# A change to a kernel

A Trainium2 kernel in raw Bass. Each change is traced through the code before it is run; then its result is given, and at the end why.

## The inputs

From the reference program:

~~~python
kernel_name = 'mk_perceiver_d1_seqx_r4_7b1e54'
~~~

The reference program's inputs, by name, type and shape:

~~~text
x: float32 [32, 32, 256]
ctx_1024: float32 [32, 257, 256]
mask_1x1xSxS2_ik1: int32 [1, 1, 32, 257]
L0_xattn_Wq: float32 [256, 256]
L0_xattn_bq: float32 [256]
L0_xattn_Wk: float32 [256, 256]
L0_xattn_bk: float32 [256]
L0_xattn_Wv: float32 [256, 256]
L0_xattn_bv: float32 [256]
L0_xattn_Wo: float32 [256, 256]
L0_xattn_bo: float32 [256]
L0_attn_W_Q: float32 [256, 256]
L0_attn_W_K: float32 [256, 256]
L0_attn_W_V: float32 [256, 256]
L0_attn_W_O: float32 [256, 256]
L0_ffn_router_w: float32 [256, 8]
L0_ffn_w0_kernel: float32 [8, 256, 1368]
L0_ffn_w1_kernel: float32 [8, 256, 1368]
L0_ffn_wo_kernel: float32 [8, 1368, 256]
~~~

## The kernel

This version passes the check below. Parts that the changes do not touch are left out, as marked.

~~~python
from contextlib import ExitStack
import concourse.bass as bass
from concourse import mybir
F32 = mybir.dt.float32
F32R = mybir.dt.float32r
I32 = mybir.dt.int32
ALU = mybir.AluOpType
ACT = mybir.ActivationFunctionType
X = mybir.AxisListType.X
P = 128
B, S, D = 32, 32, 256
SC = 257
NH, DH = 16, 16
KH = D // P
BT = P // S
TT = B // BT
HG = P // S
G = NH // HG
# ... lines 19 to 31 left out
def constants():
# ... lines 33 to 35 left out
    before = (p[:, None] < p[None, :])
    freq = np.float32(10000.0) ** (np.float32(-2.0) * np.arange(DH // 2, dtype=np.float32) / np.float32(DH))
    angle = (p % S).astype(np.float32)[:, None] * freq
    cos, sin = np.cos(angle), np.sin(angle)
    causal = np.where(np.arange(S)[None, :] <= (p % S)[:, None], 0.0, -1e30)
# ... lines 41 to 44 left out
    parts = [ident, before, np.repeat(cos, 2, 1), sin, -sin, np.tile(causal, (1, BT)), block, expert, first_slot, slot]
# ... lines 46 to 48 left out
def build(nc, x, ctx_in, mask, weights, xbq, xbk, xbv, xbo, router, w0, w1, wo, table, out):
    with ExitStack() as stack:
        program(nc, stack, x, ctx_in, mask, weights, xbq, xbk, xbv, xbo, router, w0, w1, wo, table, out)
def program(nc, stack, x, ctx_in, mask, weights, xbq, xbk, xbv, xbo, router, w0, w1, wo, table, out):
    def sb(name, shape, dt=F32, scope=stack):
        return scope.enter_context(nc.sbuf_tensor(name, shape, dt))
# ... lines 55 to 57 left out
    at = [0]
# ... lines 59 to 61 left out
    ident, before = column(P), column(P)
    cos16, sin8, nsin8 = column(DH), column(DH // 2), column(DH // 2)
    causal, block, expert_no, first_slot, slot_no = column(BT * S), column(HP), column(E), column(E), column(E * CAP)
# ... lines 65 to 69 left out
    stat_all = sb("stat_all", [P, TT, NH, 2])
# ... lines 71 to 83 left out
    mask_i = sb("mask_i", [P, SC], I32, early)
    mask_add = sb("mask_add", [P, SC], scope=early)
# ... lines 86 to 97 left out
    lastT_hi = sb("lastT_hi", [P, KH, B, S], F32R, prep)
    lastT_lo = sb("lastT_lo", [P, KH, B, S], F32R, prep)
# ... lines 100 to 103 left out
    KT = sb("KT", [P, 2, KH, SC + 1], scope=early)
    V = sb("V", [P, 4, 2, D], scope=early)
    Qb = sb("Qb", [P, 2, KH, HP, S], scope=early)
    Sc = sb("Sc", [P, 2, G, SC + 1], scope=early)
    Pr = sb("Pr", [P, 2, G, SC + 1], scope=early)
# ... lines 109 to 122 left out
    qTb = sb("qTb", [P, KH, BT, HP, S], scope=early)
    sc2 = sb("sc2", [P, G, BT, S], scope=early)
    pr2 = sb("pr2", [P, G, BT, S], scope=early)
    mx2, sum2, inv2 = (sb(n, [P, NH], scope=early) for n in ("mx2", "sum2", "inv2"))
    PTd = sb("PTd", [P, G, HG, BT, S], scope=early)
# ... lines 128 to 145 left out
    act = sb("act", [P, RH, SL])
    W2_hi, W2_lo = sb("W2_hi", [P, RW, D], F32R), sb("W2_lo", [P, RW, D], F32R)
    hid = sb("hid", [P, RH, SL])
    hid_hi, hid_lo = sb("hid_hi", [P, RW, SL], F32R), sb("hid_lo", [P, RW, SL], F32R)
    Y = sb("Y", [P, TT, 2, D])
    fin = sb("fin", [P, 4, D])
    bank = stack.enter_context(nc.psum_tensor("bank", [P, 8, 512], F32))
    bk = [bank[:, i, :] for i in range(8)]
    names = """const_in x_in bias_in bo_in last_in w_made w_hi w_lo router_in mask_in xbo_done
        ones_set maskb_set ln1_stats ln1_var ln1_rstd ln1_done
        first_made first_act first_dve
        ctx_turned ctx_hi ctx_lo k_made v_made k_ready kl_ready v_ready qb_ready s_made s_read
        p_ready sums_ready pt_made pt0_ready pt1_ready o_made o_read stats_moved
        a_inv a_last a_add a_norm a_oT_made a_oT_hi a_oT_lo a_wo_made a_x1
        b_bn b_mv b_var b_r b_y b_yT_made b_yT_hi b_yT_lo b_qk_made b_v_made b_cos b_sin b_rope b_v
        b_qkT_made b_kT b_qT b_s_made b_scaled b_max b_shift b_exp b_sum b_inv b_pn b_pT_made b_pT_act b_pT_dve
        b_oT_made b_oT_hi b_oT_lo b_wo_made b_x2
        c_bn c_mv c_var c_r c_y c_yT_made c_yT c_logits_made c_lg c_rounded c_kept r_dve r_shifted r_exp r_chosen r_pos_made r_slots r_first r_both r_disp
        r_x_made r_x_kept diag_zero
        split_act split_dve split_pool h_made gelu_done h_done hhi_done hlo_done y_made
        y_read_act y_read_dve ct_made ct_read comb_made fin_done out_done hi2 turns_ve turns_po""".split()
    sm = {n: stack.enter_context(nc.semaphore(n)) for n in names}
    w_in = [stack.enter_context(nc.semaphore(f"w_in{i}")) for i in range(8)]
    ctx_in_sem = [stack.enter_context(nc.semaphore(f"ctx_in{i}")) for i in range(4)]
    CH = [(0, 4), (4, 8), (8, HT)]
    raw_in = [stack.enter_context(nc.semaphore(f"raw_in{i}")) for i in range(len(CH))]
    def width(t):
        return min(P, HF - t * P)
    def product3(pe, dst, a_hi, a_lo, b_hi, b_lo, first, last):
        pe.matmul(dst, a_hi, b_lo, start=first, stop=False)
        pe.matmul(dst, a_lo, b_hi, start=False, stop=False)
        return pe.matmul(dst, a_hi, b_hi, start=False, stop=last)
    slots = [("bias", 0)] + [("w", i) for i in range(WF)] + [("lastT", 0), ("kl", 0)] + [("vl", c) for c in range(4)]
    slots += [("xT", c) for c in range(4)] + [("q", c) for c in range(4)]
    by_dve = [k in ("w", "xT", "lastT") for k, _ in slots]
    def free_slot(eng, n):
# ... lines 182 to 191 left out
    def exists(n, count):
        return not isinstance(n, int) or 0 <= n < count
    def beyond(n, least):
        return not isinstance(n, int) or n >= least
    def one(n):
        return slice(n, n + 1) if isinstance(n, int) else bass.ds(n, 1)
    def tile_of(array, t):
        return array[:, one(t), :].rearrange("p a n -> p (a n)")
# ... lines 200 to 203 left out
    def front(t):
        return bk[4] if isinstance(t, int) and t == TT - 1 else bk[6]
    def back(t):
        return front(t) if isinstance(t, int) and t >= TT - 2 else bk[7]
    def positions_at(k):
        return bk[(7, 4)[k]]
    def spare(t):
        at_ = SC + 1 if not isinstance(t, int) or t < TT - 2 else 2 * P if t == TT - 2 else 3 * P
        return bank[:, 0:G, at_:at_ + P]
    def values_of(t):
        return Vm[:, int(isinstance(t, int) and t == TT - 1)]
    BY_HEAD = (0, 1, 4, 5)
    BATCHES = [(0, TT - 2), (TT - 2, TT)]
    def late_weights(j, u):
        return {0: (3, 4), 1: (5, 6), 2: (7,)}.get(u, ()) if isinstance(j, int) and j == 0 else ()
    def pipeline(step):
        def run(eng):
            for j in range(3):
                step(j)
            with eng.Fori(3, TT - 1) as j:
# ... lines 224 to 230 left out
    block_ = stack.enter_context(nc.Block())
    @block_.sync
    def _(sp):
        def load_weight(i):
            if i in BY_HEAD:
                src = weights[i].rearrange("(r c x) n -> c r x n", r=HG, c=KH)
                for c in range(KH):
                    sp.dma_start(w_raw[:, i, c, :], src[c]).then_inc(w_in[i], 16)
            else:
                sp.dma_start(w_raw[:, i, :, :], weights[i].rearrange("(o p) n -> p o n", p=P)).then_inc(w_in[i], 16)
        sp.dma_start(tab[:, :], table).then_inc(sm["const_in"], 16)
        for i in range(WF):
            load_weight(i)
        sp.dma_start(last_raw[:, :], ctx_in[:, SC - 1, :]).then_inc(sm["last_in"], 16)
        for i, vec in enumerate((xbq, xbk, xbv)):
            if i < 2:
                src = vec.rearrange("(r c x) -> c r x", r=HG, c=KH)
                dst = bias_raw[KH * i:KH * i + KH, :].rearrange("c (r x) -> c r x", r=HG)
            else:
                src, dst = vec.rearrange("(k p) -> k p", p=P), bias_raw[KH * i:KH * i + KH, :]
            sp.dma_start(dst, src).then_inc(sm["bias_in"], 16)
        sp.dma_start(x_sb[:, :, :], x.rearrange("(j b) s d -> (b s) j d", b=BT)).then_inc(sm["x_in"], 16)
        sp.dma_start(bo_row[:, :], xbo.rearrange("(a n) -> a n", a=1).broadcast_to([P, D])).then_inc(sm["bo_in"], 16)
        for h in range(HG):
            sp.dma_start(mask_i[h * S:(h + 1) * S, :], mask[0, 0]).then_inc(sm["mask_in"], 16)
        def load_ctx(j, first):
            for u in range(4):
                b = 4 * j + u
                if not first:
                    sp.wait_ge(sm["ctx_turned"], b - 3)
                src = ctx_in[bass.ds(b, 1), 0:2 * P, :] if not isinstance(b, int) else ctx_in[b:b + 1, 0:2 * P, :]
                sp.dma_start(ctx_raw[:, u, :, :], src.rearrange("a (t p) d -> p (a t) d", p=P)).then_inc(ctx_in_sem[u], 16)
        load_ctx(0, True)
        for i in range(WF, 8):
            load_weight(i)
        sp.dma_start(router_sb[:, :, :], router.rearrange("(k p) e -> p k e", p=P)).then_inc(sm["router_in"], 16)
        with sp.Fori(1, TT) as j:
            load_ctx(j, False)
        def load_expert(e, first):
            for c, (t0, t1) in enumerate(CH):
                if not first:
                    for s in ("split_act", "split_dve", "split_pool"):
                        sp.wait_ge(sm[s], HT * (e - 1) + t1 + 1)
                a, z = t0 * P, min(t1 * P, HF)
                for n, w in enumerate((w0, w1)):
                    src = w[bass.ds(e, 1), :, a:z] if not first else w[e:e + 1, :, a:z]
                    sp.dma_start(raw01[:, n, :, a:z], src.rearrange("a (k p) n -> p (a k) n", p=P)).then_inc(raw_in[c], 16)
                full = z // P * P
                src = wo[bass.ds(e, 1), a:full, :] if not first else wo[e:e + 1, a:full, :]
                sp.dma_start(raw2[:, t0:full // P, :], src.rearrange("a (t p) n -> p (a t) n", p=P)).then_inc(raw_in[c], 16)
                if full < z:
                    src = wo[bass.ds(e, 1), full:z, :] if not first else wo[e:e + 1, full:z, :]
                    sp.dma_start(raw2[0:z - full, HT - 1, :], src.rearrange("a p n -> p (a n)")).then_inc(raw_in[c], 16)
        sp.wait_ge(sm["o_read"], B)
        sp.wait_ge(sm["stats_moved"], B)
        load_expert(0, True)
        with sp.Fori(1, E) as e:
            load_expert(e, False)
        sp.wait_ge(raw_in[0], 16 * RAW_DMAS[0] * E)
        sp.sem_inc(raw_in[0], 16 * RAW_DMAS[0])
        out_v = out.rearrange("(j b) s d -> (b s) j d", b=BT)
        for j in range(TT):
            sp.wait_ge(sm["fin_done"], j + 1)
            sp.dma_start(out_v[:, j, :], fin[:, j % 4, :]).then_inc(sm["out_done"], 16)
        sp.wait_ge(sm["out_done"], 16 * TT)
    @block_.tensor
    def _(pe):
        pe.wait_ge(sm["const_in"], 16)
        for n, (kind, i) in enumerate(slots):
# ... lines 300 to 304 left out
            elif kind == "w":
# ... lines 306 to 310 left out
            elif kind == "xT":
# ... lines 312 to 316 left out
            elif kind == "q":
# ... lines 318 to 324 left out
            elif kind == "lastT":
# ... lines 326 to 328 left out
            elif kind == "kl":
# ... lines 330 to 336 left out
            elif kind == "vl":
                for h in range(2):
                    b = (2 * i + h) * BT
                    for k in range(KH):
                        hi, lo = lastT_hi[:, k, b:b + BT, :], lastT_lo[:, k, b:b + BT, :]
# ... lines 342 to 346 left out
        def turn_ctx(b, r, landed):
# ... lines 348 to 350 left out
            if beyond(b, 4):
                pe.wait_ge(sm["pt1_ready"], b - 3)
            elif b > 0:
# ... lines 354 to 360 left out
        def keys(b, r):
            if not exists(b, B):
                return
            pe.wait_ge(sm["ctx_hi"], b + 1)
            pe.wait_ge(sm["ctx_lo"], b + 1)
            if beyond(b, 1):
                pe.wait_ge(sm["v_ready"], b)
            for t in range(KH):
                for k in range(KH):
                    last = product3(pe, bk[5][:, t * D:(t + 1) * D], WT_hi[:, 1, k, t * P:(t + 1) * P],
                                    WT_lo[:, 1, k, t * P:(t + 1) * P], ctxT_hi[:, r % 2, k, :],
                                    ctxT_lo[:, r % 2, k, :], k == 0, k == KH - 1)
            last.then_inc(sm["k_made"], 1)
# ... lines 374 to 383 left out
        def energies(b, r):
# ... lines 385 to 389 left out
            if beyond(b, 1):
                pe.wait_ge(sm["s_read"], 4 * b)
            if beyond(b, 2):
                pe.wait_ge(sm["pt0_ready"], b - 1)
            for c in range(KH):
                for g in range(G):
                    rows = slice(S * g, S * g + S)
                    last = pe.matmul(bk[g][64 * c:64 * c + 64, 0:SC], Qb[rows, r % 2, c, :, :], KT[rows, r % 2, c, 0:SC],
                                     start=True, stop=True)
            last.then_inc(sm["s_made"], 1)
        def turn_probs(b, r, t):
            if not exists(b, B):
                return
            if t == 0:
                pe.wait_ge(sm["p_ready"], 4 * b + 4)
                pe.wait_ge(sm["s_read"], 4 * min(b + 2, B) if isinstance(b, int) else 4 * b + 8)
                if beyond(b, 1):
                    pe.wait_ge(sm["pt0_ready"], b)
            else:
                turned = min(b + 4, B) if isinstance(b, int) else b + 4
                pe.wait_ge(sm["ctx_hi"], turned)
                pe.wait_ge(sm["ctx_lo"], turned)
                if isinstance(b, int) and b > B - 4:
                    pe.wait_ge(sm["pt1_ready"], b)
            for g in range(G):
                dst = spare(0)[:, g, :] if t == 0 else bk[4][:, g * P:(g + 1) * P]
                last = pe.transpose(dst, Pr[:, r % 2, g, t * P:(t + 1) * P], ident)
            last.then_inc(sm["pt_made"], 1)
        def outputs(b, r, t):
# ... lines 419 to 422 left out
            pe.wait_ge(sm["pt0_ready"], b + 1)
            pe.wait_ge(sm["pt1_ready"], b + 1)
            pe.wait_ge(sm["v_ready"], b + 1)
            if isinstance(b, int) and b == 0:
                pe.wait_ge(sm["w_lo"], 4)
            if beyond(b, 1):
                pe.wait_ge(sm["o_read"], b)
# ... lines 430 to 433 left out
            last.then_inc(sm["o_made"], 1)
# ... lines 435 to 443 left out
        def turn_cross(t):
# ... lines 445 to 447 left out
            if isinstance(t, int) and t == 0:
                pe.wait_ge(sm["w_lo"], 8 - WF)
            if isinstance(t, int) and t == TT - 1:
                pe.wait_ge(sm["pt1_ready"], B)
            elif beyond(t, 1):
# ... lines 453 to 487 left out
        def turn_qk(t):
            if not exists(t, TT):
                return
            pe.wait_ge(sm["b_rope"], t + 1)
            pe.wait_ge(sm["b_v"], t + 1)
            for i in range(4):
                last = pe.transpose(front(t)[:, i * P:(i + 1) * P], qk[:, i * P:(i + 1) * P], ident)
            last.then_inc(sm["b_qkT_made"], 1)
        def scores(t):
# ... lines 497 to 500 left out
            if isinstance(t, int) and t == TT - 2:
                pe.wait_ge(sm["pt0_ready"], B)
            for b in range(BT):
                for c in range(KH):
                    for g in range(G):
                        rows = slice(S * g, S * g + S)
                        last = pe.matmul(spare(t)[64 * c:64 * c + 64, g, b * S:(b + 1) * S], qTb[rows, c, b, :, :],
                                         kT[rows, c, b * S:(b + 1) * S], start=True, stop=True)
# ... lines 509 to 525 left out
        def self_outputs(t):
# ... lines 527 to 531 left out
            if back(t) is bk[7]:
                pe.wait_ge(sm["o_read"], BT * t + 2 * BT + 2)
                if beyond(t, 1):
                    pe.wait_ge(sm["c_lg"], t)
            for k in range(KH):
                for a in range(HP):
                    for q in range(BT):
                        h = NH // KH * k + HP * q + a
                        last = pe.matmul(back(t)[S * q:S * q + S, k * P:(k + 1) * P],
                                         values_of(t)[:, h // HP, 3 * DH * a:3 * DH * a + S], PTd[:, h // HG, h % HG, :, :],
# ... lines 542 to 552 left out
        def turn_router(t):
# ... lines 554 to 556 left out
            if back(t) is bk[7]:
                pe.wait_ge(sm["o_read"], B if isinstance(t, int) and t == TT - 3 else BT * t + 3 * BT - 1)
# ... lines 559 to 561 left out
        def logits(t):
            if not exists(t, TT):
                return
            pe.wait_ge(sm["c_yT"], t + 1)
            if back(t) is bk[7]:
                pe.wait_ge(sm["o_read"], min(BT * t + 3 * BT, B) if isinstance(t, int) else BT * t + 3 * BT)
            for k in range(KH):
                last = pe.matmul(back(t)[:, 0:E], yTf[:, k, :], router_sb[:, k, :], start=k == 0, stop=k == KH - 1)
            last.then_inc(sm["c_logits_made"], 1)
        turn_ctx(0, 0, 16)
        keys(0, 0)
        values(0, 0)
        turn_ctx(1, 1, 16)
        def step(j):
            for u in range(4):
                b = 4 * j + u
                energies(b, u)
                if u == 0:
                    project_self(j - 2, True)
                    project_out(j - 3)
                elif u == 1:
                    scores(j - 2)
                elif u == 2:
                    turn_cross(j - 1)
                elif u == 3:
# ... lines 587 to 598 stand in the diff
                elif u == 3:
# ... lines 600 to 609 stand in the diff
                    turn_weight(i)
        pipeline(step)(pe)
        pe.sem_inc(sm["h_made"], 1)
        def positions(k):
            t0, t1 = BATCHES[k]
            n = (t1 - t0) * E
            pe.wait_ge(sm["r_chosen"], k + 1)
            if k == 0:
                pe.wait_ge(sm["o_read"], B)
            at_ = positions_at(k)
# ... lines 620 to 639 left out
        y_, z = TT - 2, TT - 1
        after_self(y_ - 1, False)
        turn_probs(B - 1, (B - 1) % 4, 0)
        project_self(y_, True)
        project_out(y_ - 1)
        turn_probs(B - 1, (B - 1) % 4, 1)
        outputs(B - 2, (B - 2) % 4, y_ - 1)
        turn_qk(y_)
# ... lines 648 to 652 left out
        logits(y_ - 1)
# ... lines 654 to 657 left out
        turn_qk(z)
# ... lines 659 to 667 left out
        logits(y_)
# ... lines 669 to 672 left out
        logits(z)
# ... lines 674 to 684 left out
        def up(half_, n):
# ... lines 686 to 692 left out
            for i in range(2):
                for k in range(KH):
                    last = product3(pe, bk[3 * i + n % RH][0:w, 0:SL], W01_hi[:, n % RW, i, k, 0:w],
                                    W01_lo[:, n % RW, i, k, 0:w], XT_hi[:, k, one(e), :], XT_lo[:, k, one(e), :],
# ... lines 697 to 713 left out
        with pe.Fori(0, E // EQ) as half_:
# ... lines 715 to 726 left out
    def _(ac):
        for n, (kind, i) in enumerate(slots):
# ... lines 729 to 732 left out
            elif kind == "w":
                last = ac.activation(WT_hi[:, i, :, :], src.rearrange("p (k n) -> p k n", k=KH), ACT.Copy)
            elif kind == "xT":
                last = ac.activation(xnT_hi[:, :, i * D:(i + 1) * D], src.rearrange("p (k n) -> p k n", k=KH), ACT.Copy)
            elif kind == "q":
                t, n0 = i // 2, i % 2 * 512
                last = ac.activation(QT[:, t, n0:n0 + 512], src, ACT.Identity, bias=bq_col[:, t:t + 1])
            elif kind == "lastT":
                last = ac.activation(lastT_hi[:, :, :, :].rearrange("p k b s -> p (k b) s"),
                                     src[:, 0:KH * B].unsqueeze(2).broadcast_to([P, KH * B, S]), ACT.Copy)
            elif kind == "kl":
                for t in range(KH):
                    last = ac.activation(KLT[:, t, :], src[:, t * B:(t + 1) * B], ACT.Identity, bias=bk_col[:, t:t + 1])
            elif kind == "vl":
# ... lines 747 to 751 left out
        def split_ctx(b, r):
# ... lines 753 to 755 left out
            if beyond(b, 2):
                ac.wait_ge(sm["v_made"], b - 1)
            ac.activation(ctxT_hi[:, r % 2, :, :], halves(bk[4]), ACT.Copy).then_inc(sm["ctx_hi"], 1)
        def keep_keys(b, r):
# ... lines 760 to 762 left out
            if beyond(b, 2):
# ... lines 764 to 768 left out
        def keep_values(b, r):
            if not exists(b, B):
                return
            ac.wait_ge(sm["v_made"], b + 1)
            if beyond(b, 4):
                ac.wait_ge(sm["o_made"], b - 3)
            ac.activation(V[:, r % 4, :, :], bk[5].rearrange("p (t n) -> p t n", t=2), ACT.Copy)\
              .then_inc(sm["v_ready"], 1)
        def exps(b, r, gs):
            if not exists(b, B):
                return
            for g in gs:
                ac.wait_ge(sm["s_read"], 4 * b + g + 1)
                if g == 0 and beyond(b, 2):
                    ac.wait_ge(sm["pt_made"], 2 * b - 2)
                    ac.wait_ge(sm["stats_moved"], b - 1)
                ac.activation(Pr[:, r % 2, g, 0:SC], Sc[:, r % 2, g, 0:SC], ACT.Exp, bias=nmax[:, r % 2, g:g + 1],
                              scale=-1.0, accum_out=Pr[:, r % 2, g, SC:SC + 1]).then_inc(sm["p_ready"], 1)
        def keep_probs(b, r):
            if not exists(b, B):
                return
            ac.wait_ge(sm["pt_made"], 2 * b + 1)
            if beyond(b, 2):
                ac.wait_ge(sm["o_made"], b - 1)
            ac.activation(PT[:, r % 2, 0, :, :], spare(0), ACT.Copy)\
              .then_inc(sm["pt0_ready"], 1)
        def keep(t, made, dst, src, ready):
            if not exists(t, TT):
                return
            ac.wait_ge(sm[made], t + 1)
            if made == "b_v_made" and beyond(t, 1) and front(t) is bk[6]:
# ... lines 800 to 813 left out
        def split_norm(t):
            keep(t, "b_yT_made", yT_hi[:, :, :], halves(front(t)[:, 0:D]), "b_yT_hi")
# ... lines 816 to 821 left out
        def keep_logits(t):
            if exists(t, TT):
                keep(t, "c_logits_made", tile_of(lg, t), back(t)[:, 0:E], "c_lg")
        def self_exp(t):
# ... lines 826 to 828 left out
            if beyond(t, 1):
                ac.wait_ge(sm["b_pT_made"], t)
            ac.activation(pr2[:, :, :, :], sc2[:, :, :, :], ACT.Exp).then_inc(sm["b_exp"], 1)
        def spread_probs(t):
            if not exists(t, TT):
                return
            ac.wait_ge(sm["diag_zero"], 1)
            ac.wait_ge(sm["b_pT_made"], t + 1)
            if beyond(t, 1):
                ac.wait_ge(sm["b_oT_made"], t)
            for b in range(2):
                last = ac.activation(PTd[b * S:(b + 1) * S, :, :, b, :],
                                     spare(t)[b * S:(b + 1) * S].rearrange("p g (h s) -> p g h s", s=S), ACT.Copy)
            last.then_inc(sm["b_pT_act"], 1)
        split_ctx(0, 0)
        keep_keys(0, 0)
        keep_values(0, 0)
        split_ctx(1, 1)
# ... lines 847 to 876 stand in the diff
        def split(half_, n):
            if n >= NT:
                return
            e, t = EQ * half_ + n // HT, n % HT
            w = width(t)
            split_ready(ac, e, t)
            wait_freed(ac, "h_made", half_, n, RW)
            ac.activation(W01_hi[:, n % RW, :, :, 0:w].rearrange("p i k n -> p (i k) n"),
                          raw01[:, :, :, t * P:t * P + w].rearrange("p i k n -> p (i k) n"), ACT.Copy)\
              .then_inc(sm["split_act"], 1)
        def keep_expert(half_, q):
            ac.wait_ge(sm["y_made"], done(half_, HT * q + HT - 1))
            for g in range(2):
                dst = Y[q * CAP:(q + 1) * CAP, g::4, one(half_), :].rearrange("p h a n -> p (h a) n")
# ... lines 891 to 910 left out
        y_, z = TT - 2, TT - 1
        keep_probs(B - 1, (B - 1) % 4)
# ... lines 913 to 917 left out
        keep_logits(y_ - 1)
        split_norm(z)
        spread_probs(y_)
# ... lines 921 to 926 left out
        spread_probs(z)
# ... lines 928 to 930 left out
        keep_logits(y_)
# ... lines 932 to 934 left out
        keep_logits(z)
# ... lines 936 to 946 left out
        with ac.Fori(0, E // EQ) as half_:
# ... lines 948 to 963 left out
    def _(ve):
        ve.memset(ones[:, :], 1.0)
        ve.memset(half[:, :], -0.5).then_inc(sm["ones_set"], 1)
        def low(n, kind, i):
# ... lines 968 to 971 left out
            elif kind == "xT":
                hi, lo = xnT_hi[:, :, i * D:(i + 1) * D], xnT_lo[:, :, i * D:(i + 1) * D]
            if kind == "lastT":
                hi, lo = (z[:, :, :, :].rearrange("p k b s -> p (k b) s") for z in (lastT_hi, lastT_lo))
                src = src[:, 0:KH * B].unsqueeze(2).broadcast_to([P, KH * B, S])
# ... lines 977 to 1003 left out
        def split_ctx(b, r):
# ... lines 1005 to 1007 left out
            if beyond(b, 2):
# ... lines 1009 to 1011 left out
        def maxima(b, r, pair, t):
            if not exists(b, B):
                return
            ve.wait_ge(sm["s_made"], b + 1)
            if pair == 0 and r % 2 and exists(t, TT):
                ve.wait_ge(sm["b_s_made" if r == 1 else "b_pT_made"], t + 1)
            for q in range(2):
                g = 2 * pair + q
                if beyond(b, 2):
                    ve.wait_ge(sm["p_ready"], 4 * b - 7 + g)
                ve.sem_inc(sm["turns_ve"], 1)
                ve.tensor_tensor_reduce(Sc[:, r % 2, g, 0:SC], bk[g][:, 0:SC], mask_add[:, :], -0.25, 3e38,
                                        ALU.add, ALU.min, nmax[:, r % 2, g:g + 1]).then_inc(sm["s_read"], 1)
        def rows_of(array, b, r):
            t = b // BT if isinstance(b, int) else (b - r) // BT
            return array[r * S:(r + 1) * S, one(t)]
        def keep_outputs(b, r):
            if not exists(b, B):
                return
            ve.wait_ge(sm["o_made"], b + 1)
            rows = rows_of(O_all, b, r).rearrange("p a n -> p (a n)").rearrange("p (g h d) -> p g h d", g=G, h=HG)
            for h in range(HG):
# ... lines 1034 to 1050 stand in the diff
                ve.wait_ge(sm["o_made"], b - 1)
            ve.tensor_copy(PT[:, r % 2, 1, :, :], bk[4].rearrange("p (g n) -> p g n", g=G)).then_inc(sm["pt1_ready"], 1)
        def invert_sums(t):
            if not exists(t, TT):
                return
            ve.wait_ge(sm["stats_moved"], BT * t + BT)
            if beyond(t, 1):
                ve.wait_ge(sm["a_norm"], t)
            ve.sem_inc(sm["turns_ve"], 1)
            ve.reciprocal(rinv[:, :], stat_all[:, one(t), :, 1].rearrange("p a h -> p (a h)")).then_inc(sm["a_inv"], 1)
        def split_cross(t):
            if not exists(t, TT):
                return
            ve.wait_ge(sm["a_oT_hi"], t + 1)
            for k in range(KH):
                last = ve.scalar_tensor_tensor(out=OT_lo[:, k, :], in0=front(t)[:, k * P:(k + 1) * P], scalar=bv_col[:, k:k + 1],
                                               in1=f(OT_hi[:, k, :]), op0=ALU.add, op1=ALU.subtract)
            last.then_inc(sm["a_oT_lo"], 1)
        def add_and_norm(t, who, part):
# ... lines 1070 to 1072 left out
            if part == 1:
                ve.wait_ge(sm[who + "_r"], t + 1)
                if beyond(t, 1):
# ... lines 1076 to 1083 left out
            if beyond(t, 1):
# ... lines 1085 to 1097 left out
        def split_norm(t):
            low_parts(t, "b_yT_hi", yT_lo[:, :, :], halves(front(t)[:, 0:D]), yT_hi[:, :, :], "b_yT_lo")
        def split_self(t):
            low_parts(t, "b_oT_hi", O2T_lo[:, :, :], halves(back(t)[:, 0:D]), O2T_hi[:, :, :], "b_oT_lo")
        def rotate(t):
            if not exists(t, TT):
                return
            ve.wait_ge(sm["b_qk_made"], t + 1)
            if beyond(t, 1):
                ve.wait_ge(sm["b_qkT_made"], t)
            pq = front(t).rearrange("p (h d) -> p h d", d=DH)
            turned = qk[:, :].rearrange("p (h d) -> p h d", d=DH)
            ve.tensor_tensor(turned, pq, cos16.unsqueeze(1).broadcast_to([P, 2 * NH, DH]), ALU.mult).then_inc(sm["b_cos"], 1)
            ve.tensor_tensor(qk_s[:, :, 0::2], pq[:, :, 1::2], nsin8.unsqueeze(1).broadcast_to([P, 2 * NH, DH // 2]),
                             ALU.mult)
            ve.tensor_tensor(qk_s[:, :, 1::2], pq[:, :, 0::2], sin8.unsqueeze(1).broadcast_to([P, 2 * NH, DH // 2]),
                             ALU.mult).then_inc(sm["b_sin"], 1)
        def spread_queries(t):
            if not exists(t, TT):
                return
            ve.wait_ge(sm["b_kT"], t + 1)
            if beyond(t, 1):
                ve.wait_ge(sm["b_s_made"], t)
            ve.tensor_tensor(qTb[:, :, :, :, :].rearrange("p k b h s -> p (k b) h s"),
                             front(t)[:, 0:D].rearrange("p (kb s) -> p kb s", s=S).unsqueeze(2).broadcast_to([P, KH * BT, HP, S]),
# ... lines 1123 to 1129 stand in the diff
            if beyond(t, 1):
                ve.wait_ge(sm["b_exp"], t)
# ... lines 1132 to 1137 stand in the diff
            ve.tensor_tensor(flat(sc2), flat(sc2), mx2[:, :].unsqueeze(2).broadcast_to([P, NH, S]), ALU.subtract)\
              .then_inc(sm["b_shift"], 1)
        def add_probs(t):
            if not exists(t, TT):
                return
            ve.wait_ge(sm["b_exp"], t + 1)
            if beyond(t, 1):
                ve.wait_ge(sm["b_pn"], t)
            ve.tensor_reduce(sum2[:, :], flat(pr2), X, ALU.add).then_inc(sm["b_sum"], 1)
            ve.wait_ge(sm["b_sum"], t + 1)
            ve.reciprocal(inv2[:, :], sum2[:, :]).then_inc(sm["b_inv"], 1)
        def spread_probs(t):
            if not exists(t, TT):
                return
            ve.wait_ge(sm["diag_zero"], 1)
            ve.wait_ge(sm["b_pT_made"], t + 1)
            if beyond(t, 1):
                ve.wait_ge(sm["b_oT_made"], t)
            for b in range(2, BT):
                last = ve.tensor_copy(PTd[b * S:(b + 1) * S, :, :, b, :],
                                      spare(t)[b * S:(b + 1) * S].rearrange("p g (h s) -> p g h s", s=S))
            last.then_inc(sm["b_pT_dve"], 1)
        split_ctx(0, 0)
        split_ctx(1, 1)
        ve.wait_ge(sm["maskb_set"], 1)
        def step(j):
# ... lines 1164 to 1197 stand in the diff
        pipeline(step)(ve)
        count = [0]
        def chain(ins):
            ins.then_inc(sm["r_dve"], 1)
            count[0] += 1
            ve.wait_ge(sm["r_dve"], count[0])
        def batch(k):
            t = slice(*BATCHES[k])
            n = t.stop - t.start
            return t, n, (lambda a: a[:, t].unsqueeze(2).broadcast_to([P, n, E])), \
# ... lines 1208 to 1245 left out
        def weigh(t):
            ve.tensor_scalar(C_all[:, t, :], slot_no, slot_of[:, 0, t:t + 1], gate[:, 0, t:t + 1], ALU.is_equal, ALU.mult)
            if t >= 2:
                ve.wait_ge(sm["r_both"], t - 1)
            ve.tensor_scalar(second[:, t % 2, :], slot_no, slot_of[:, 1, t:t + 1], gate[:, 1, t:t + 1],
                             ALU.is_equal, ALU.mult).then_inc(sm["r_first"], 1)
        def tokens_of(t):
            ve.wait_ge(sm["r_both"], t + 1)
            if t >= 2:
# ... lines 1255 to 1268 stand in the diff
        add_probs(y_)
        add_and_norm(z, "b", 1)
        split_norm(z)
        spread_probs(y_)
        rotate(z)
        shift_logits(0)
        gates_of(0)
        choose(0, 0)
# ... lines 1277 to 1282 stand in the diff
        add_probs(z)
        add_and_norm(y_, "c", 0)
        weigh(1)
        add_and_norm(y_, "c", 1)
        tokens_of(0)
        spread_probs(z)
        tokens_of(1)
        weigh(2)
        tokens_of(2)
# ... lines 1292 to 1321 left out
        def keep_expert(half_, q):
            ve.wait_ge(sm["y_made"], done(half_, HT * q + HT - 1))
            for g in range(2, 4):
                dst = Y[q * CAP:(q + 1) * CAP, g::4, one(half_), :].rearrange("p h a n -> p (h a) n")
# ... lines 1326 to 1333 left out
        with ve.Fori(0, E // EQ) as half_:
# ... lines 1335 to 1358 left out
    def _(po):
# ... lines 1360 to 1367 left out
        po.wait_ge(sm["first_act"], NS)
        po.wait_ge(sm["first_dve"], sum(by_dve))
        def spread(b, r):
            if not exists(b, B):
                return
            if beyond(b, 2):
                po.wait_ge(sm["s_made"], b - 1)
            for_b = slice(b * S, (b + 1) * S) if isinstance(b, int) else bass.ds(b * S, S)
            po.tensor_tensor(Qb[:, r % 2, :, :, :], QT[:, :, for_b].unsqueeze(2).broadcast_to([P, KH, HP, S]),
# ... lines 1377 to 1382 stand in the diff
            if not exists(t, TT):
                return
            if beyond(t, 1):
                po.wait_ge(sm["a_oT_made"], t)
            po.wait_ge(sm["a_inv"], t + 1)
            prob = stat_all[:, one(t), :, 0].rearrange("p a h -> p (a h)")
            po.tensor_tensor(by_head(Ot[:, :]), by_head(tile_of(VL_all, t)), prob.unsqueeze(2).broadcast_to([P, NH, DH]),
                             ALU.mult).then_inc(sm["a_last"], 1)
            po.wait_ge(sm["o_read"], BT * t + BT)
# ... lines 1392 to 1396 left out
        def rotate(t):
            if not exists(t, TT):
                return
            po.wait_ge(sm["b_cos"], t + 1)
            po.wait_ge(sm["b_sin"], t + 1)
            po.tensor_tensor(qk[:, :], qk[:, :], qk_s[:, :, :].rearrange("p h d -> p (h d)"), ALU.add).then_inc(sm["b_rope"], 1)
        def scale_probs(t):
# ... lines 1404 to 1407 left out
            po.tensor_tensor(probs, probs, inv2[:, :].unsqueeze(2).broadcast_to([P, NH, S]), ALU.mult).then_inc(sm["b_pn"], 1)
# ... lines 1409 to 1418 left out
            po.tensor_copy(tile_of(y_hi, t), y2[:, :]).then_inc(sm["c_rounded"], 1)
            po.wait_ge(sm["c_rounded"], t + 1)
            po.tensor_tensor(tile_of(y_lo, t), y2[:, :], f(tile_of(y_hi, t)), ALU.subtract).then_inc(sm["c_kept"], 1)
        spread(0, 0)
        po.wait_ge(sm["xbo_done"], TT)
        def step(j):
            if isinstance(j, int) and j == 1:
                po.wait_ge(sm["w_lo"], 8 - WF)
                po.memset(PTd[:, :, :, :, :], 0.0)
# ... lines 1428 to 1433 stand in the diff
                elif u == 1:
                    finish_cross(j - 1)
                elif u == 2:
                    scale_probs(j - 2)
                    power(j - 1, "b")
                elif u == 3:
                    rotate(j - 1)
        pipeline(step)(po)
        def add_choices(t):
# ... lines 1443 to 1448 stand in the diff
        scale_probs(y_)
        power(z, "b")
        rotate(z)
        scale_probs(z)
        add_choices(0)
        add_choices(1)
        power(y_, "c")
        keep_normed(y_)
        add_choices(2)
# ... lines 1458 to 1466 left out
        with po.Fori(0, E // EQ) as half_:
# ... lines 1468 to 1481 left out
def make(nc, arrays):
    ap = {n: nc.dram_tensor(f"in_{n}", a.shape, mybir.dt.from_np(a.dtype), kind="ExternalInput").ap()
          for n, a in arrays.items()}
    out = nc.dram_tensor("out", (B, S, D), F32, kind="ExternalOutput").ap()
# ... lines 1486 to 1498 left out
~~~

## The check

Each version is built for the chip and then run in the instruction-level simulator with its race detector on. The run must end, and the outputs must be finite and agree with the reference within bounds. A version can fail by a data race, a semaphore race, a deadlock, NaN or inf, wrong values, a read of memory that it has not written, or a refusal by the build. The simulator fills memory that was never written with NaN and refuses most reads of bytes that still belong to an earlier tile. The race detector takes semaphore waits and drains, with what follows from them, as order. Queue order serves between TensorE's matmuls and transposes, except in the row-tile case below; on another engine it does not order a compute instruction's write after an earlier compute instruction's read, whatever the distance. It also counts as data races, when nothing orders them, two engines on one PSUM bank and 32-partition quadrant, reads included; two matmuls from different row tiles of one tiling mode into one bank and quadrant; and two Pool instructions in which different Q7 cores both read or both write the same 16 partitions, the cores being counted from each operand's start partition. A wait on an engine's compute instruction covers its earlier compute instructions. Most reads of SBUF or PSUM bytes last written under another tensor's name are refused, padding included.

## Change 1, to the kernel above

~~~diff
--- before.py
+++ after.py
@@ -587,12 +587,13 @@
                     turn_self_probs(j - 2)
                     turn_norm(j - 1)
                 turn_ctx(b + 2, (u + 2) % 4, 16 * (j + 1 + (u + 2) // 4))
+                if u == 0:
+                    keys(b + 1, (u + 1) % 4)
+                    turn_qk(j - 2)
                 outputs(b - 2, (u - 2) % 4, j - 3 if u < 3 else -1)
-                if u == 0:
-                    turn_qk(j - 2)
-                keys(b + 1, (u + 1) % 4)
+                if u > 0:
+                    keys(b + 1, (u + 1) % 4)
                 if u == 1:
-                    logits(j - 3)
                     after_self(j - 2, True)
                 elif u == 2:
                     project_cross(j - 1)
@@ -600,10 +601,12 @@
                     project_self(j - 1, False)
                     after_self(j - 2, False)
                 turn_probs(b - 1, (u - 1) % 4, 0)
+                turn_probs(b - 1, (u - 1) % 4, 1)
                 if u == 0:
                     turn_router(j - 3)
-                turn_probs(b - 1, (u - 1) % 4, 1)
-                if u == 3:
+                elif u == 1:
+                    logits(j - 3)
+                elif u == 3:
                     self_outputs(j - 2)
                 values(b + 1, (u + 1) % 4)
                 for i in late_weights(j, u):
@@ -847,30 +850,30 @@
         def step(j):
             for u in range(4):
                 b = 4 * j + u
-                exps(b, u, (0, 1))
                 if u == 0:
                     keep_self_values(j - 2)
                 elif u == 2:
                     split_cross(j - 1)
                 elif u == 3:
                     split_norm(j - 1)
+                exps(b, u, (0,))
                 split_ctx(b + 2, u)
+                exps(b, u, (1, 2, 3))
                 if u == 0:
                     keep_self_keys(j - 2)
-                exps(b, u, (2, 3))
-                if u == 1:
-                    keep_logits(j - 3)
                 elif u == 3:
                     spread_probs(j - 2)
                 keep_keys(b + 1, (u + 1) % 4)
+                if u == 1:
+                    keep_logits(j - 3)
+                keep_probs(b - 1, (u - 1) % 4)
                 if u == 0:
                     keep_router(j - 3)
-                keep_probs(b - 1, (u - 1) % 4)
-                keep_values(b + 1, (u + 1) % 4)
                 if u == 1:
                     self_exp(j - 2)
-                elif u == 3:
+                if u == 3:
                     split_self(j - 2)
+                keep_values(b + 1, (u + 1) % 4)
                 for i in late_weights(j, u):
                     split_weight(i)
         pipeline(step)(ac)
@@ -1034,17 +1037,8 @@
                 src = bk[7][h * S:(h + 1) * S, D:2 * D].rearrange("p (g h d) -> p g h d", g=G, h=HG)[:, :, h, :]
                 last = ve.tensor_copy(rows[:, :, h, :], src)
             last.then_inc(sm["o_read"], 1)
-        def move_stats(b, r):
-            ve.wait_ge(sm["p_ready"], 4 * b + 4)
-            rows = rows_of(stat_all, b, r).rearrange("p a h k -> p (a h) k").rearrange("p (g h) k -> p g h k", h=HG)
-            for h in range(HG):
-                last = ve.tensor_copy(rows[:, :, h, :], Pr[h * S:(h + 1) * S, r % 2, :, SC - 1:SC + 1])
-            last.then_inc(sm["stats_moved"], 1)
-        def keep_probs(b, r, part):
-            if not exists(b, B):
-                return
-            if part == 0:
-                move_stats(b, r)
+        def keep_probs(b, r):
+            if not exists(b, B):
                 return
             ve.wait_ge(sm["pt_made"], 2 * b + 2)
             if beyond(b, 2):
@@ -1123,7 +1117,7 @@
                              block.unsqueeze(1).unsqueeze(3).broadcast_to([P, KH * BT, HP, S]), ALU.mult)\
               .then_inc(sm["b_qT"], 1)
         flat = lambda t: t[:, :, :, :].rearrange("p g b s -> p (g b) s")
-        def shift_scores(t):
+        def scale_scores(t):
             if not exists(t, TT):
                 return
             ve.wait_ge(sm["b_s_made"], t + 1)
@@ -1132,6 +1126,9 @@
             ve.scalar_tensor_tensor(out=sc2[:, :, :, :].rearrange("p g b s -> p g (b s)"), in0=spare(t), scalar=0.25,
                                     in1=causal.unsqueeze(1).broadcast_to([P, G, BT * S]), op0=ALU.mult, op1=ALU.add)\
               .then_inc(sm["b_scaled"], 1)
+        def shift_scores(t):
+            if not exists(t, TT):
+                return
             ve.wait_ge(sm["b_scaled"], t + 1)
             ve.tensor_reduce(mx2[:, :], flat(sc2), X, ALU.max).then_inc(sm["b_max"], 1)
             ve.wait_ge(sm["b_max"], t + 1)
@@ -1164,34 +1161,32 @@
             for u in range(4):
                 b = 4 * j + u
                 maxima(b, u, 0, j - 2)
+                maxima(b, u, 1, j - 2)
                 if u == 0:
                     add_and_norm(j - 3, "c", 0)
                 elif u == 1:
-                    invert_sums(j - 1)
+                    scale_scores(j - 2)
                 elif u == 2:
+                    add_probs(j - 2)
                     split_cross(j - 1)
+                elif u == 3:
+                    split_norm(j - 1)
+                    spread_probs(j - 2)
                 split_ctx(b + 2, u)
-                keep_outputs(b - 2, (u - 2) % 4)
                 if u == 0:
                     add_and_norm(j - 3, "c", 1)
                     spread_queries(j - 2)
-                elif u == 3:
-                    split_norm(j - 1)
-                maxima(b, u, 1, j - 2)
+                keep_outputs(b - 2, (u - 2) % 4)
                 if u == 1:
+                    invert_sums(j - 1)
                     shift_scores(j - 2)
                 elif u == 2:
                     add_and_norm(j - 1, "b", 0)
-                elif u == 3:
-                    spread_probs(j - 2)
-                    rotate(j - 1)
-                keep_probs(b - 1, (u - 1) % 4, 0)
+                keep_probs(b - 1, (u - 1) % 4)
                 if u == 2:
                     add_and_norm(j - 1, "b", 1)
-                keep_probs(b - 1, (u - 1) % 4, 1)
-                if u == 1:
-                    add_probs(j - 2)
                 elif u == 3:
+                    rotate(j - 1)
                     split_self(j - 2)
                 for i in late_weights(j, u):
                     split_weight(i)
@@ -1255,14 +1250,14 @@
                 ve.wait_ge(sm["r_x_made"], t - 1)
             ve.tensor_scalar(disp[:, t % 2, :], C_all[:, t, :], 0.0, None, ALU.not_equal).then_inc(sm["r_disp"], 1)
         y_, z = TT - 2, TT - 1
-        keep_probs(B - 1, (B - 1) % 4, 0)
         add_and_norm(y_ - 1, "c", 0)
-        keep_probs(B - 1, (B - 1) % 4, 1)
+        keep_probs(B - 1, (B - 1) % 4)
         keep_outputs(B - 2, (B - 2) % 4)
         add_and_norm(y_ - 1, "c", 1)
         invert_sums(z)
         spread_queries(y_)
         keep_outputs(B - 1, (B - 1) % 4)
+        scale_scores(y_)
         shift_scores(y_)
         split_cross(z)
         add_and_norm(z, "b", 0)
@@ -1277,6 +1272,7 @@
         spread_queries(z)
         choose(0, 1)
         split_self(y_)
+        scale_scores(z)
         shift_scores(z)
         slots_of(0)
         weigh(0)
@@ -1377,6 +1373,17 @@
                              block.unsqueeze(1).unsqueeze(3).broadcast_to([P, KH, HP, S]), ALU.mult)\
               .then_inc(sm["qb_ready"], 1)
             po.tensor_copy(KT[:, r % 2, :, 2 * P:SC], KLT[:, :, one(b)]).then_inc(sm["kl_ready"], 1)
+        def rows_of(array, b, r):
+            t = b // BT if isinstance(b, int) else (b - r) // BT
+            return array[r * S:(r + 1) * S, one(t)]
+        def move_stats(b, r):
+            if not exists(b, B):
+                return
+            po.wait_ge(sm["p_ready"], 4 * b + 4)
+            rows = rows_of(stat_all, b, r).rearrange("p a h k -> p (a h) k").rearrange("p (g h) k -> p g h k", h=HG)
+            for h in range(HG):
+                last = po.tensor_copy(rows[:, :, h, :], Pr[h * S:(h + 1) * S, r % 2, :, SC - 1:SC + 1])
+            last.then_inc(sm["stats_moved"], 1)
         def by_head(ap):
             return ap.rearrange("p (h d) -> p h d", d=DH)
         def finish_cross(t):
@@ -1428,6 +1435,7 @@
                 po.memset(Vm[:, :, :, :], 0.0).then_inc(sm["diag_zero"], 1)
             for u in range(4):
                 spread(4 * j + u + 1, (u + 1) % 4)
+                move_stats(4 * j + u - 1, (u - 1) % 4)
                 if u == 0:
                     power(j - 3, "c")
                     keep_normed(j - 3)
@@ -1443,6 +1451,7 @@
             po.wait_ge(sm["r_first"], t + 1)
             po.tensor_tensor(C_all[:, t, :], C_all[:, t, :], second[:, t % 2, :], ALU.add).then_inc(sm["r_both"], 1)
         y_, z = TT - 2, TT - 1
+        move_stats(B - 1, (B - 1) % 4)
         power(y_ - 1, "c")
         keep_normed(y_ - 1)
         finish_cross(z)
~~~

### Trace

1. Hunks in order.
- PE 587: at u == 0, `keys` (bk[5]) and `turn_qk` (front bank) move ahead of `outputs` (bk[7]); `logits` leaves the first u == 1 place.
- PE 600: `turn_router` and `logits` (back bank) now follow both `turn_probs`.
- ACT 847: `exps` splits into (0,) and (1, 2, 3); the keep calls, `self_exp` and `split_self` are reordered.
- DVE 1034: `move_stats` is removed; `keep_probs` loses `part`.
- DVE 1123, 1132: `shift_scores` is cut into `scale_scores` (reads `spare(t)`, writes `sc2`, raises `b_scaled`) and `shift_scores`.
- DVE 1164: both `maxima` come first; `add_probs` moves to u == 2; `rotate` goes behind `keep_probs`.
- DVE 1255, 1277: the tail drops part 0 and adds `scale_scores(y_)`, `scale_scores(z)`.
- POOL 1377, 1428, 1443: `rows_of` and `move_stats` are added on GpSimd (reads `Pr`, writes `stat_all`, waits `p_ready`, raises `stats_moved`), called in `step` and once in the tail.

2. Constants. P = 128 and S = 32 give BT = 4, TT = 8, HG = 4, G = 4. `pipeline` runs step(0), step(1), step(2), then a loop j = 3..6. So b runs 0..27 by the printed bounds; lines 224 to 230 are left out, and the tail's use of B - 1 = 31 shows that a step(7) is among them.

3. Legality on GpSimd. `Pr` and `stat_all` both come from `sb`, so they are SBUF, F32. The PSUM ban on GpSimd does not touch this copy. Start partitions are multiples of 32, and later dims step inside the row. The source `Pr[h*S:(h+1)*S, r % 2, :, 256:258]` has shape [32, 4, 2], as does `rows[:, :, h, :]`. Column 257 lies inside `SC + 1` = 258.

4. Are the bytes read written first? `exps` writes `Pr[:, r % 2, g, 0:SC]` and the accumulator into `SC:SC + 1`, raising `p_ready` once per g. With (0,) and then (1, 2, 3) the order is still g = 0..3, four per b. `po.wait_ge(sm["p_ready"], 4 * b + 4)` gives 4 for b = 0, 56 for b = 13 and 128 for b = 31, each after all four groups. That wait closes the read.

5. Count of `stats_moved`. `move_stats(4 * j + u - 1, ...)` is skipped at -1 by `exists`, covers 0..30 over j = 0..7, and the tail adds 31. The total is 32 = B, which meets `sp.wait_ge(sm["stats_moved"], B)`. In the loop, `(b - r) // BT` for u = 0 is (4j - 1 - 3) // 4 = j - 1, the right tile. `exps` overwrites slot r % 2 after `ac.wait_ge(sm["stats_moved"], b - 1)`, which means move b - 2 is done. `invert_sums(t)` waits 4t + 4, all four row blocks of tile t.

6. Neighbours inside `move_stats`. The `for h` loop issues four `po.tensor_copy` in a row, and only `last` carries an increment; no wait stands between them. For b = 0, r = 0:
- h = 0 reads `Pr` partitions 0-31, writes `stat_all` partitions 0-31, heads 0, 4, 8, 12.
- h = 1 reads partitions 32-63, writes partitions 0-31, heads 1, 5, 9, 13.
- h = 2 reads 64-95, h = 3 reads 96-127, both write 0-31.
The bytes written differ, since the head index is g * 4 + h. The Trainium skill, "GPSIMD Engine Reference", states that consecutive Pool instructions are no barrier between the Q7 cores, and that each core serves 16 partitions.

7. Do different cores touch the same 16 partitions among those four? The check counts cores from each operand's start partition. Each operand here spans 32 partitions from its start, so core 0 has the first 16 and core 1 the next 16. On the write side all four copies start at r * 32: partitions 0-15 go to core 0 and 16-31 to core 1 in every one. On the read side the four ranges are disjoint. Among these four alone the rule finds no pair.

8. Do different cores meet against the neighbours outside the function? In the full-width instructions, core k has partitions 16k..16k+15. Just before `move_stats` stands `spread`, whose last instruction is `po.tensor_copy(KT[:, r % 2, :, 2 * P:SC], KLT[:, :, one(b)]).then_inc(sm["kl_ready"], 1)`, starting at partition 0 over all 128. The first live call is j = 0, u = 1: `spread(2, 2)` and then `move_stats(0, 0)`.
- The `spread` instructions read partitions 32-47 with core 2 and 48-63 with core 3.
- Copy h = 1 starts its read at partition 32, so core 0 reads 32-47 and core 1 reads 48-63.
Different cores read the same 16 partitions. The rule is stated by partition, not by byte or tensor.

9. Does a wait order those two? Between them is only `po.wait_ge(sm["p_ready"], 4)`. That count comes from `exps(0)`, behind `s_read`, `s_made` 1 and `energies(0)`, whose first waits are left out. It concerns the operands of b = 0, made by `spread(0, 0)`. `spread(2, 2)` waits `s_made` >= 1 and so starts after `energies(0)`; `exps(0)` needs only `s_read` 1..4. On ACT, what precedes `exps(0, 0, (1, 2, 3))` is `split_ctx(2, 0)`, fed by PE's `turn_ctx(2)`, which is issued before `energies(1)`. Nothing in that chain passes through `qb_ready` or `kl_ready` of `spread(2)`, consumed only at `energies(2)`. GpSimd itself does not wait on either. The pair is unordered.

10. The same holds later. For b = 1, r = 1 the writes start at partition 32, core 0 writing 32-47, while `spread(3, 3)` writes `Qb` and `KT` there with core 2. Afterwards, `spread(b + 3)` follows the four copies with only a wait on `s_made`. In the printed passing code every Pool operand starts at partition 0, so these copies are the first with shifted core counts.

11. Remaining places, briefly.
- `finish_cross` reads `stat_all` on Pool after `a_inv` >= t + 1, which follows `stats_moved` >= 4t + 4: ordered.
- Cycle at u == 1: Pool issues `move_stats(4j)` before `finish_cross(j - 1)`. DVE's `invert_sums(j - 1)` needs `stats_moved` >= 4j, raised at Pool's u == 0. `p_ready` 16j + 4 comes from ACT's u == 0. No loop forms there.
- `scale_scores` reads `spare(t)` in banks 0-3 after `b_s_made`; DVE's next `maxima` raises `s_read` later, and `energies(b)` waits 4b, covering it. `turn_probs(b - 1, ., 0)` writes `spare(0)` after `s_read` >= 4b + 4, raised by `maxima(b, u, 1)`, which now precedes `scale_scores` at u == 1. That wait does not cover the read, and the old order had `shift_scores` after that `maxima` as well; the lines of `after_self` that may order it are left out.
- The bk[7] reorderings rest partly on left-out lines of `outputs` and `turn_router`.

12. Weighing. Operands are legal, counts agree, and no deadlock shows in the printed lines. The Pool copies with start partitions 32, 64 and 96 sit beside full-width `spread` instructions with no ordering wait, on every schedule, from j = 0, u = 1. The bank questions of step 11 are only possible, come later and are of the same class. The forecast is a data race, reported between `spread` and the first `move_stats` on GpSimd.

Verdict before the run: it fails with a data race (chance of passing: 22 in 100).

### Result

The version failed with a data race.

~~~text
RaceCondition: Serialization hazard (Pool instruction with Q7 core 2 reading SBUF partitions 32-47 then Pool instruction with Q7 core 0 reading SBUF partitions 32-47): the earlier instruction is Pool instruction #20 and engine Pool is only synchronized with Pool instructions through #16 when the current instruction issues; two Q7 cores both reading, or both writing, the same 16 SBUF partitions at the same time can corrupt data and hang the Pool engine (seen on trn2 hardware). Make the Pool engine wait for the earlier instruction's completion before it issues the current one.
Earlier instruction:
I-7136 :  PL TensorCopy out=[dt.float32@KT_set+256:[[1032, 128], [258, 2]]] in=[dt.float32@KLT_set+2:[[64, 128], [32, 2]]]  update:S[kl_ready]++1
Current instruction:
I-7139 :  PL TensorCopy out=[dt.float32@stat_all_set+2:[[256, 32], [8, 4], [1, 2]]] in=[dt.float32@Pr_set+66304:[[2064, 32], [258, 4], [1, 2]]] 
~~~

## Trying a fix

Step 8 found it: #20 is `move_stats(0, 0)`'s h = 1 copy on core 0, against core 2 of `spread(2, 2)`'s `kl_ready` copy. Pool must wait on both sides of `move_stats`; `b_rope` serves at b = 30, 31, where no `spread` precedes.

~~~diff
--- before.py
+++ after.py
@@ -1380,4 +1380,5 @@
             if not exists(b, B):
                 return
+            po.wait_ge(sm["kl_ready"], min(b + 3, B) if isinstance(b, int) else b + 3)
             po.wait_ge(sm["p_ready"], 4 * b + 4)
             rows = rows_of(stat_all, b, r).rearrange("p a h k -> p (a h) k").rearrange("p (g h) k -> p g h k", h=HG)
@@ -1385,4 +1386,5 @@
                 last = po.tensor_copy(rows[:, :, h, :], Pr[h * S:(h + 1) * S, r % 2, :, SC - 1:SC + 1])
             last.then_inc(sm["stats_moved"], 1)
+            po.wait_ge(sm["stats_moved"], b + 1)
         def by_head(ap):
             return ap.rearrange("p (h d) -> p h d", d=DH)
@@ -1436,5 +1438,6 @@
             for u in range(4):
                 spread(4 * j + u + 1, (u + 1) % 4)
-                move_stats(4 * j + u - 1, (u - 1) % 4)
+                if exists(4 * j + u, B - 1):
+                    move_stats(4 * j + u - 1, (u - 1) % 4)
                 if u == 0:
                     power(j - 3, "c")
@@ -1452,4 +1455,6 @@
             po.tensor_tensor(C_all[:, t, :], C_all[:, t, :], second[:, t % 2, :], ALU.add).then_inc(sm["r_both"], 1)
         y_, z = TT - 2, TT - 1
+        po.wait_ge(sm["b_rope"], TT - 1)
+        move_stats(B - 2, (B - 2) % 4)
         move_stats(B - 1, (B - 1) % 4)
         power(y_ - 1, "c")
~~~

`kl_ready` at b + 3 covers every Pool instruction through `spread(b + 2)`; `stats_moved` at b + 1 covers the copies before the next one. In the tail `b_rope` at 7 covers `rotate(6)`, and `exps(31)` needs only `stats_moved` 30, so deferring b = 30 closes no printed cycle. Counts still end at 32. The main risk is a hidden bank 0-3 or bank 7 race from the reordering, which rests on left-out waits. Chance of passing: 70 in 100.

The patched version passed the check.

The run confirms that the waits on both sides of `move_stats` cure the fault; it was in the simulator, not on a chip. The cause says "#20 is `move_stats(0, 0)`'s h = 1 copy": #20 is the earlier instruction, `spread`'s `kl_ready` copy. The copies stay on GpSimd, without overlap with their Pool neighbours. Deferring b = 30 was not tested alone. The hidden bank races that the forecast feared did not show.

## Why change 1 failed

The deciding rule is the check's and the message's: two Q7 cores reading, or writing, the same 16 partitions unordered are a race, whatever the tensors, with cores counted from the operand's start partition. The `p_ready` wait does not follow the neighbouring `spread`. Before the change VectorE ran these copies, so no Q7 core took part. The message reports corruption and hangs on trn2 hardware.

The trace in hindsight. Step 8 decided it, and it holds. Two side claims are too strong. In step 11, the `s_read` wait of `energies` does not cover `scale_scores`: `energies(4j + 2)` waits for 16j + 8, which `maxima(4j + 1)` raises before `scale_scores(j - 2)` at u == 1. That pair is ordered otherwise, likely through the `ctx_lo` wait of `turn_probs(4j, 1)`. In step 10, "only a wait on `s_made`" holds at j = 0 for u == 1 and u == 2, but from j = 1 the printed waits of `finish_cross` on `a_inv` and `o_read` also stand between at u == 1. Neither bears on the reported pair. Step 9 rested partly on the left-out waits of `energies`; the message confirms that the `kl_ready` copy was not covered. Step 2 inferred step(7) from the tail. The write-side pair of step 10 was not run separately; the waits of the patched version order it too. The doubts of step 11, on `scale_scores` against `turn_probs` in `spare` and on bk[7], concern lines that the patch does not edit. The check finds no race in the patched version; what orders them likely stands in left-out lines.

To carry over. When an instruction moves onto GpSimd, count cores from each operand's start partition and compare with the Pool instructions before and after it, reads against reads and writes against writes, across different tensors. Where different cores meet on the same 16 partitions, test whether a wait that covers the earlier instruction's completion, direct or through other engines, or an explicit drain of Pool, stands before the later one.
